# A change to a kernel

A Trainium2 kernel in raw Bass. Each change is traced through the code before it is run; then its result is given, and at the end why.

## The inputs

From the reference program:

~~~python
kernel_name = 'mk_gnn_resnorm_d2_gnn_r16_66db2a'
~~~

The reference program's inputs, by name, type and shape:

~~~text
x: float32 [3125, 256]
src: int32 [100000]
dst: int32 [100000]
edge_type_4: int32 [100000]
L0_gnn_W: float32 [256, 256]
L1_gnn_weights: float32 [4, 4, 256, 256]
L1_gnn_roots: float32 [4, 256, 256]
L1_gnn_biases: float32 [4, 256]
L1_gnn_ln_gamma: float32 [4, 256]
L1_gnn_ln_beta: float32 [4, 256]
~~~

## The kernel

This version passes the check below. Parts that the changes do not touch are left out, as marked.

~~~python
import concourse.bass as bass
from concourse import mybir
from contextlib import ExitStack
def build_program(nc, x, src, dst, etype, w0, weights, roots, biases, gammas, betas, out,
                  h0_table, h_tables, inv_dram, x1_dram, placed_dram):
    f32, f16, i32 = mybir.dt.float32, mybir.dt.float16, mybir.dt.int32
    ALU = mybir.AluOpType
    ACT = mybir.ActivationFunctionType
    AXX = mybir.AxisListType.X
    N, D = x.shape
    E = src.shape[0]
    L, R = weights.shape[0], weights.shape[1]
    P = 128
    NW = -(-N // P)
    TAIL = N - (NW - 1) * P
    NPAD = NW * P
    KT = D // P
    EP = 125
    EC = E // EP
    assert EP * EC == E
    KH, H = 2, 4
    K = 7
    assert KH * (H - 1) < K <= KH * H
    NDE = E * K // NW
    NT = (E - NDE + NW * (P - 1)) // P
    NT += NT % 2
    DT = (NDE + NW * H * (P - 1)) // P
    DT += (NT + DT) % 2
    NTA = NT + DT
    NB = NW * (1 + H)
    ND = NW * H
    HALF = 8
    BODY = 2 * HALF
    MSGS = 16
    RING = MSGS + 4
    WINS = 8
    AW = KH * R * P
    AF = 4
    OH = 4
    HITS = 4
    FB = 22
    FEW = 4
    DA = 5
    NOWHERE = 2 * AW
    assert NOWHERE + AW <= 6 * 512
    done_at = [(j + 1) * NT // NW for j in range(NW)]
    NPS = 4
    SB = 8
    SU = 2 * SB
    SM = 5
    SS = SB - SM
    SR = 2 * SM
    HB = NTA // 2
    WB = NT // 2
    assert HB * 2 == NTA and WB * 2 == NT and HB <= 512 and EC % SU == 0
    CW = 5
    NC = NW // CW
    SLOT = (0, 1, 0, 1, 2)
    CD = CW * D
    EPS = 1e-5
    LOWBITS = 9
    LOW = 1 << LOWBITS
    placed_dram = nc.dram_tensor("placed_rows", (P * NTA, 2), f32, kind="Internal").ap()
    count_dram = nc.dram_tensor("count_blocks", (ND, P, AW), f32, kind="Internal").ap()
    ctx = ExitStack()
    with ctx:
        def sb(name, shape, dt=f32):
            return ctx.enter_context(nc.sbuf_tensor(name, shape, dt))
        def sem(name):
            return ctx.enter_context(nc.semaphore(name))
        ident = sb("ident", [P, P])
        ones = sb("ones", [P, P])
        before = sb("before", [EP, EP])
        iota = sb("iota", [P, R * P])
        iota16 = sb("iota16", [P, NTA], f16)
        g_src = sb("g_src", [P, NT], i32)
        g_rel = sb("g_rel", [P, NT], i32)
        node = sb("node", [P, NT])
        key = sb("key", [P, NT])
        weight = sb("weight", [P, NT])
        win_i = sb("win_i", [1, NT], i32)
        order_i = sb("order_i", [1, NW], i32)
        dis = sb("dis", [P, NW])
        X = sb("X", [P, NW * D])
        arena = sb("arena", [P, 12800 + 6400])
        X1 = arena[:, NW * D:2 * NW * D]
        KA = NW * D // (R * D)
        hcache = arena[:, 0:KA * R * D].rearrange("p (c r d) -> p c r d", c=KA, r=R)
        acc = arena[:, 12800:12800 + NW * D]
        inv_b = arena[:, 0:R * NPAD]
        msg = sb("msg", [P, MSGS, D])
        idx = sb("idx", [P, 2 * SS], i32)
        EM = 32
        emat = sb("emat", [P, EM, P])
        more_blocks = sb("more_blocks", [P, K - AF, R * P])
        blocks = ([emat[:, BODY + k * R:BODY + (k + 1) * R, :].rearrange("p r d -> p (r d)")
                   for k in range(AF)] + [more_blocks[:, k, :] for k in range(K - AF)])
        assert BODY + AF * R <= EM
        found = sb("found", [P, R, P], f16)
        zeros16 = sb("zeros16", [P, R * P], f16)
        d_key = sb("d_key", [P, DT])
# ... lines 102 to 128 left out
        TURNS = (R - 1) * D // 4
        assert DT <= 2 * TURNS and TURNS % FEW == 0
        slots = [msg[:, k, :] for k in range(MSGS)] + [hout[:, CW - 1, k * D:(k + 1) * D]
                                                       for k in range(RING - MSGS)]
        y_win, e_win, x_win = (hout[:, 3, k * D:(k + 1) * D] for k in range(3))
        at = [0]
        def tmp(cols, dt=f32):
            a = arena[0:EP, at[0]:at[0] + cols]
            at[0] += cols
            return a if dt is f32 else a.bitcast(dt)
        src_i, dst_i, typ_i = tmp(EC, i32), tmp(EC, i32), tmp(EC, i32)
        t1_i, t2_i = tmp(EC, i32), tmp(EC, i32)
# ... lines 141 to 148 left out
        HC = EC // 2
        in_halves = (lambda a: a.rearrange("p (h c) -> p h c", h=2))
        EX = EC + SB
        d_hi, record, pos = tmp(EC // 2, f16), tmp(2 * EC), tmp(EC)
# ... lines 153 to 162 left out
        assert SR * NTA // 2 <= 5 * EC + EC // 2 + EC
        cells = emat[0:EP, :, :].rearrange("p a b -> p (a b)").bitcast(f16)
        batch = SB * P
        lane_hot, node_hot = (cells[:, k * 2 * batch:(k + 1) * 2 * batch]
# ... lines 167 to 169 left out
        assert 4 * batch + 2 * SR * P <= 2 * EM * P
        flat = emat[:, :, :].rearrange("p a b -> p (a b)")
        placed = flat[:, 0:2 * NTA].rearrange("p (t v) -> p t v", v=2)
        assert 2 * NTA + NT + DT <= EM * P
# ... lines 174 to 180 left out
        src_hot = [v[:, P * R:P * R + P * KH] for v in pairs]
        assert OH * (P * R + P * KH) // 2 <= BODY * P
        spare = [D, D, D, D, D]
        def small(p, cols, dt=f32, slot=0):
            a = hout[0:p, slot, spare[slot]:spare[slot] + cols]
            spare[slot] += cols
            assert spare[slot] <= R * D
            return a if dt is f32 else a.bitcast(dt)
        after_i = small(1, DT, i32)
        is_new = msg[0:1, 8:12, :].rearrange("p a b -> p (a b)")[:, 0:DT].bitcast(i32)
        turns_i = msg[0:1, 0:8, :].rearrange("p a b -> p (a b)")[:, 0:4 * DT].bitcast(i32)
        after_of, set_of, open_of, shut_of = (
            turns_i.rearrange("p (t v) -> p t v", v=4)[:, :, k] for k in range(4))
        before16 = small(EP, EP // 2 + 1, f16)[:, 0:EP]
        ident16 = small(NB, NB // 2 + 1, f16)[:, 0:NB]
        ident512 = small(NB, NB // 2 + 1, f16)[:, 0:NB]
        one_col = small(EP, NB, f16)[:, 0:2 * NB - 1]
        tot_col = small(NB, 1)
        start_col = small(NB, 1)
        tot_pick = small(NB, NB)
        tot_d = sb("tot_d", [P, 1])
        d_first = sb("d_first", [P, 1])
        top = sb("top", [P, NW])
        n_tiles_i = small(P, NB, i32, slot=2)
        n_tiles = small(P, NB, slot=2)
        d_size = small(P, ND, slot=2)
        d_end = small(P, ND, slot=2)
        d_start = small(P, ND, slot=2)
        d_col = small(ND, 1, slot=2)
        d_pick = small(ND, ND, slot=4)
        size_key = sb("size_key", [P, NW])
        place = sb("place", [P, NW])
        order = sb("order", [P, NW])
        order_step = sb("order_step", [P, NW])
        leaving = sb("leaving", [EP, 2 * SS, 2])
        pick = small(NW, NW, slot=2)
        order_col = sb("order_col", [NW, 1])
        first_col = sb("first_col", [NW, 1])
        t_start = small(P, NB, slot=2)
        t_first = sb("t_first", [P, NW])
        pair_a, pair_b = (msg[:, 4 * k:4 * k + 3, :].rearrange("p a b -> p (a b)")[:, 0:NW * NW]
                          .rearrange("p (w v) -> p w v", w=NW) for k in range(2))
        cnt = sb("cnt", [P, R * NW])
        inv = sb("inv", [P, R * NW])
        inv_t = sb("inv_t", [R * NW, P])
        deg = sb("deg", [P, NW])
        deg1 = sb("deg1", [P, NW])
        deg_s = sb("deg_s", [P, NW])
        psum = ctx.enter_context(nc.psum_tensor("psum", [P, 8 * 512], f32))
        banks = [psum[:, i * 512:(i + 1) * 512] for i in range(8)]
        assert 2 * AW <= 6 * 512 and EC // 2 <= 512
        col_ps = psum[:, 6 * 512:8 * 512].rearrange("p (h c) -> p h c", h=2)[:, :, 0:EC // 2]
        rank_ps = [psum[:, s * 1024:(s + 1) * 1024].rearrange("p (h c) -> p h c", h=2)
                   [:, :, 0:EC // 2] for s in range(2)]
        dense_ps = banks[4:6]
        agg_ps = banks[0:NPS]
        xt_ps = banks[0:2]
        even_ps, odd_ps = banks[6], banks[7]
        win_t_ps, root_ps, win_ps = even_ps, odd_ps, (odd_ps, even_ps)
        w0_ps = (banks[2], banks[3], banks[4])
        sa_ps, sb_ps, cnt_ps, misc_ps, inv_ps = banks[0:2], banks[2:4], banks[4], banks[5], banks[6]
        s_edges = sem("s_edges")
        s_x = sem("s_x")
        s_w0 = sem("s_w0")
        s_w = sem("s_w")
        s_root = sem("s_root")
        s_gb = sem("s_gb")
        s_const = sem("s_const")
        s_pool = sem("s_pool")
        s_dve = sem("s_dve")
        s_tot = sem("s_tot")
        s_base = sem("s_base")
        s_hot = sem("s_hot")
        s_sort_mm = sem("s_sort_mm")
        s_sorted = sem("s_sorted")
        s_inv = sem("s_inv")
        s_inv_t = sem("s_inv_t")
        s_inv_s = sem("s_inv_s")
        s_inv_w = sem("s_inv_w")
        s_inv_b = sem("s_inv_b")
        s_deg = sem("s_deg")
        s_degs = sem("s_degs")
        s_dis = sem("s_dis")
        s_xpad = sem("s_xpad")
        s_tp = sem("s_tp")
        s_xt = sem("s_xt")
        s_hmm = sem("s_hmm")
        s_hev = sem("s_hev")
        s_hw = [sem(f"s_hw{j}") for j in range(CW)]
        s_msg = [sem(f"s_msg{k}") for k in range(RING)]
        s_em = sem("s_em")
        s_mm = sem("s_mm")
        s_acc = sem("s_acc")
        s_min = sem("s_min")
        s_exp = sem("s_exp")
        s_apart = sem("s_apart")
        s_h0 = sem("s_h0")
        s_lane = sem("s_lane")
        s_ab = sem("s_ab")
        s_sq = sem("s_sq")
        s_first = sem("s_first")
        s_nmr = sem("s_nmr")
        s_x1w = sem("s_x1w")
        s_x1 = sem("s_x1")
        s_step = sem("s_step")
        s_var = sem("s_var")
        s_wsd = sem("s_wsd")
        s_xn = sem("s_xn")
        s_xc = sem("s_xc")
        s_tw = sem("s_tw")
# ... lines 291 to 318 left out
        s_hc = sem("s_hc")
        s_dstep = sem("s_dstep")
        s_dense = sem("s_dense")
        s_outn = sem("s_outn")
        s_out = sem("s_out")
        MM0 = BODY
        ACC0 = NPS
        BUF = 2
        SORT0 = SU
        ONE0 = 1
        NFIRST, NSTEP, NFIN = 3, 5, 5
        block = ctx.enter_context(nc.Block())
        def cols(tensor, start, n):
            return tensor[:, bass.ds(start, n)]
        def window_at(eng, j):
            return nc.values_load_multi_w_load_instructions(
                order_i[0:1, bass.ds(j, 1)], engines=[eng], min_val=0, max_val=NW - 1,
                skip_runtime_bounds_check_because="a window's number is below NW")[1][0]
        def dense_tile(j, i):
            d = done_at[j - 1] if j else 0
            return d + 1 + i * 16 // (K * R) if j else 14 + i * 7 // (K * R)
        def put(work, t, step):
            work.setdefault(t, []).append(step)
        def run(work, t):
            for step in work.get(t, ()):
                step()
        def apart(eng):
            eng.sem_inc(s_apart, 1)
        @block.sync
        def _(sp):
# ... lines 349 to 359 left out
            def load_weights(l):
                for k in range(KT):
                    sp.dma_start(w_sb[:, k, :, :],
                                 weights[bass.ds(l, 1), :, k * P:(k + 1) * P, :]
                                 .rearrange("l r p o -> p (l r) o")).then_inc(s_w, 16)
            def load_root(l):
                sp.dma_start(root_sb[:, :, :],
                             roots[bass.ds(l, 1), :, :].rearrange("l (k p) o -> p (l k) o", p=P)
                             ).then_inc(s_root, 16)
                sp.dma_start(bias_sb[:, :], biases[bass.ds(l, 1), :]).then_inc(s_root, 16)
            def load_affine(l):
                for v, to in ((gammas, gamma_sb), (betas, beta_sb)):
                    sp.dma_start(to[:, :], v[bass.ds(l, 1), :].to_broadcast([P, D])
                                 ).then_inc(s_gb, 16)
# ... lines 374 to 394 left out
            def load_cache(q):
                for i in range(K):
                    c = nc.values_load_multi_w_load_instructions(
                        top_i[0:1, i:i + 1], engines=[mybir.EngineType.SP], min_val=0,
                        max_val=NW - 1,
                        skip_runtime_bounds_check_because="a chunk's number is below NW")[1][0]
                    if q == 0:
                        sp.dma_start(hcache0[i], h0_view[bass.ds(c, 1), :, :]
                                     .rearrange("w p o -> (w p) o")).then_inc(s_hc, 16)
                    else:
                        sp.dma_start(hcaches[i], h_views[q % 2][bass.ds(c, 1), :, :, :]
                                     .rearrange("w p r o -> (w p) r o")).then_inc(s_hc, 16)
# ... lines 407 to 414 left out
            for q in range(L + 1):
# ... lines 416 to 428 left out
                def store(j):
                    v = window_at(mybir.EngineType.SP, j)
                    if q == 0:
                        sp.wait_ge(s_xn, j + 1)
                        sp.dma_start(x1_view[bass.ds(v, 1), :, :]
                                     .rearrange("w p d -> (w p) d"),
                                     x_win).then_inc(s_x1w, 16)
                    sp.wait_ge(s_half_out, j * 2 + 2 * (q * NW + 1))
                    sp.dma_start(h_views[(q + 1) % 2][bass.ds(v, 1), :, :, :]
                                 .rearrange("w p r o -> (w p) r o"),
                                 hout[:, 0, :].rearrange("p (r o) -> p r o", r=R)
                                 ).then_inc(s_hs, 16)
                def refill(used, j):
                    for c in range(K):
                        h, k = divmod(c, KH)
                        sp.wait_ge(s_used, used * K + (q * NW * K + c + 1))
                        sp.dma_start(blocks[c].rearrange("p (o k) -> p o k", o=1),
                                     count_dram[bass.ds(j * H + h, 1), :,
                                                k * R * P:(k + 1) * R * P]
                                     .rearrange("o p k -> p o k")
                                     ).then_inc(s_counts[c], 16)
# ... lines 450 to 454 left out
                if q < L:
                    refill(NW - 1, 0)
                    store(NW - 2)
                    store(NW - 1)
            ov = acc.rearrange("p (w d) -> p w d", w=NW)
            sp.wait_ge(s_outn, NW)
            for c in range(NC):
# ... lines 462 to 467 left out
        def _(pool):
# ... lines 469 to 498 left out
            def gather(q, table, rows):
                if q == 0:
                    pool.wait_ge(s_sparse, 1)
                    for j in range(CW):
                        pool.wait_ge(s_hw[j], 16 * NC)
                else:
                    pool.wait_ge(s_hs, (q * NW + ONE0) * 16)
                for t in range(NT):
                    n = q * NT + t
                    if n >= RING:
                        pool.wait_ge(s_mm, MM0 + n + 1 - RING)
                    pool.indirect_dma_start(
                        out=slots[n % RING], out_offset=None, in_=table[:, :],
                        in_offset=bass.IndirectOffsetOnAxis(ap=rows[:, t:t + 1], axis=0)
                    ).then_inc(s_msg[n % RING], 16)
            pool.wait_ge(s_h0, NW)
            pool.memset(acc, 0.0).then_inc(s_acc, ACC0)
            gather(0, h0_table, g_src)
            for q in range(1, L + 1):
                gather(q, h_tables[q % 2], g_rel)
        @block.tensor
        def _(pe):
            pe.wait_ge(s_const, 1)
            pe.sem_inc(s_hmm, BUF)
            def transpose_window(w):
                c, j = divmod(w, CW)
                pe.wait_ge(s_xt, w + (BUF if j == 0 else BUF - 1))
                for k in range(KT):
                    tp = pe.transpose(xt_ps[j % 2][:, k * P:(k + 1) * P],
                                      X[:, w * D + k * P:w * D + (k + 1) * P], ident[:, :])
                tp.then_inc(s_tp, 1)
            def multiply_window(w):
                s = SLOT[w % CW]
                pe.wait_ge(s_xt, w + BUF + 1)
                pe.wait_ge(s_hev, w + BUF - 1)
                for k in range(KT):
                    mm = pe.matmul(w0_ps[s][:, 0:D], xt[:, s, k * P:(k + 1) * P],
                                   w0_sb[:, k, :], start=(k == 0), stop=(k == KT - 1))
                mm.then_inc(s_hmm, 1)
            def column_counts(w, n, first):
                k = first + w
                pe.wait_ge(s_hit, k + 1)
                for h in range(2):
                    mm = pe.matmul(col_ps[0:n, h, :], one_col[:, NB - 1 - w:NB - 1 - w + n],
                                   in_halves(hits[k % HITS])[:, h, :],
                                   start=(w == 0), stop=(w == n - 1))
                mm.then_inc(s_counted, 1)
            def to_all_rows(n, at):
                pe.matmul(misc_ps[:, at:at + n], ones[0:n, :], tot_pick[0:n, 0:n],
                          start=True, stop=True).then_inc(s_base, 1)
            def dense_sums():
                pe.wait_ge(s_tot, 2)
                pe.matmul(misc_ps[0:EP, 0:1], before[:, :], tot_d[0:EP, :],
                          start=True, stop=True).then_inc(s_base, 1)
            def first_product(w):
                if w + 1 < NW:
                    transpose_window(w + 1)
                multiply_window(w)
# ... lines 557 to 589 left out
            def window_transposed(q, n):
                pe.wait_ge(s_xn, n + 1)
                pe.wait_ge(s_ev, n + ONE0)
                for k in range(KT):
                    tp = pe.transpose(win_t_ps[:, k * P:(k + 1) * P],
                                      x_win[:, k * P:(k + 1) * P], ident[:, :])
                tp.then_inc(s_tw, 1)
            def window_product(q, n, h, k):
                if h == 0 and k == 0:
                    pe.wait_ge(s_xe, n + (ONE0 + 1))
                    pe.wait_ge(s_w, (q + 1) * (16 * KT))
                mm = pe.matmul(win_ps[h][:, :], xt[:, 0, k * P:(k + 1) * P],
                               w_sb[:, k, 2 * h:2 * h + 2, :].rearrange("p r o -> p (r o)"),
                               start=(k == 0), stop=(k == KT - 1))
                if k == KT - 1:
                    mm.then_inc(s_half, 1)
            def window_root(q, n, k):
                if k == 0:
                    pe.wait_ge(s_half_out, 2 * n + 1)
                    pe.wait_ge(s_root, (q + 1) * 32)
                pe.matmul(root_ps[:, 0:D], xt[:, 0, k * P:(k + 1) * P], root_sb[:, k, :],
                          start=(k == 0), stop=False)
                if k == KT - 1:
                    pe.matmul(root_ps[:, 0:D], ones[0:1, :], bias_sb[:, :],
                              start=False, stop=True).then_inc(s_hm, 1)
            def window_work(q, work):
                first = 15 if q else 11
                for j in range(NW):
                    n, at0 = q * NW + j, done_at[j] + first
                    put(work, at0, lambda n=n: window_transposed(q, n))
                    for i in range(2 * KT):
                        h, k = divmod(i, KT)
                        put(work, NT if j == NW - 2 else at0 + 4 + i,
                            lambda n=n, h=h, k=k: window_product(q, n, h, k))
                    for k in range(KT):
                        put(work, NT if j == NW - 2 else at0 + 7 + 2 * KT + k,
                            lambda n=n, k=k: window_root(q, n, k))
            def dense_product(q, j, i):
                n, (c, r) = q * NW + j, divmod(i, R)
                if i == 0:
                    pe.wait_ge(s_hc, (q + 1) * (16 * K))
                    if n:
                        pe.wait_ge(s_dense, n)
                if r == 0:
                    pe.wait_ge(s_counts[c], (n + 1) * 16)
                if q:
                    to, first = dense_ps[r // 2][:, r % 2 * D:(r % 2 + 1) * D], r % 2 == 0
                    last = r % 2 == 1
                    rows = hcaches[c][:, r, :]
                else:
                    to, first, rows = dense_ps[0][:, 0:D], r == 0, hcache0[c]
                    last = r == R - 1
                mm = pe.matmul(to, blocks[c][:, r * P:(r + 1) * P], rows,
                               start=(c == 0 and first), stop=(c == K - 1 and last))
                if r == R - 1:
                    mm.then_inc(s_used, 1)
            def aggregate(q):
                if q > 0:
                    pe.wait_ge(s_ev, q * NW + ONE0)
                work = {}
                if q < L:
                    window_work(q, work)
                for j in range(NW):
                    for i in range(K * R):
                        put(work, dense_tile(j, i), lambda j=j, i=i: dense_product(q, j, i))
                for t in range(NT):
                    n = q * NT + t
                    run(work, t)
                    pe.wait_ge(s_em, n + 1)
                    pe.wait_ge(s_msg[n % RING], (n // RING + 1) * 16)
                    pe.wait_ge(s_acc, ACC0 + n + 1 - NPS)
                    pe.matmul(agg_ps[n % NPS][:, 0:D], emat[:, n % BODY, :], slots[n % RING],
                              start=True, stop=True).then_inc(s_mm, 1)
                for late in sorted(work):
                    if late >= NT:
                        run(work, late)
            pe.sem_inc(s_mm, MM0)
            count_edges()
            pe.wait_ge(s_wcol, 1)
            for half in range(2):
                pe.matmul(banks[6 + half][0:1, 0:WB], order_col[:, :],
                          win_ge[:, half * WB:(half + 1) * WB], start=True, stop=True)
            pe.matmul(misc_ps[0:1, 0:DT], ones[0:ND, 0:1], begun_ge, start=True, stop=True
                      ).then_inc(s_wmm, 1)
            pe.wait_ge(s_hev, BUF + NW)
            for w in range(NB):
                rank(w)
            pe.wait_ge(s_rank, NB)
            sums = [(sa_ps[0], HB), (sa_ps[1], HB), (sb_ps[0], HB), (sb_ps[1], HB),
                    (cnt_ps, R * NW)]
            for ps, n in sums:
                mm = pe.matmul(ps[:, 0:n], zeros16[0:EP, 0:P], zeros16[0:EP, 0:n],
                               start=True, stop=False)
            mm.then_inc(s_sort_mm, SORT0)
            with pe.Fori(0, EC // SU) as i:
                for k in range(SU):
                    b, m = divmod(k, SB)
                    n = b * SM + m
                    if m < SM:
                        pe.wait_ge(s_hot, i * SR + (n + 1))
                        pe.wait_ge(s_ab, i * SR + (n + 1))
                        for ps, slot in ((sa_ps, slot_a), (sb_ps, slot_b)):
                            for half in range(2):
                                pe.matmul(ps[half][:, 0:HB], slot[:, n, :],
                                          tile_hot[:, n, half * HB:(half + 1) * HB],
                                          start=False, stop=False)
                    pe.matmul(cnt_ps[:, 0:R * NW], node_hot[:, b, m, :], rw_hot[:, b, m, :],
                              start=False, stop=False).then_inc(s_sort_mm, 1)
            for ps, n in sums:
                mm = pe.matmul(ps[:, 0:n], zeros16[0:EP, 0:P], zeros16[0:EP, 0:n],
                               start=False, stop=True)
            mm.then_inc(s_sorted, 1)
            pe.wait_ge(s_inv, 1)
            pe.transpose(inv_ps[0:R * NW, 0:P], inv[:, :], ident[:, :]).then_inc(s_inv_t, 1)
            pe.wait_ge(s_decoded, 1)
            def begin_set(at):
                return pe.matmul(cols(psum, at, R * P), zeros16[:, 0:P], zeros16[:, :],
                                 start=True, stop=False)
            def end_set(at):
                return pe.matmul(cols(psum, at, 1), zeros16[:, 0:P], zeros16[:, 0:1],
                                 start=False, stop=True)
            def build_counts():
                for c in range(KH):
                    begin_set(NOWHERE + c * R * P)
                    begin_set(c * R * P)
                for t in range(DT):
# ... lines 716 to 726 left out
                    if t:
                        pe.wait_ge(s_free, after & 127)
                        for c in range(KH):
                            mm = end_set(shut + c * R * P if c else shut)
                            if c == KH - 1:
                                mm.then_inc(s_built, 1)
                            begin_set(opened + c * R * P if c else opened)
                        pe.wait_ge(s_built, t)
                    pe.wait_ge(s_oh, t + 1)
                    for c in range(KH):
                        pe.matmul(cols(psum, at + c * R * P if c else at, R * P),
                                  src_hot[t % OH][:, c * P:(c + 1) * P], key_hot[t % OH],
                                  start=False, stop=False)
# ... lines 740 to 749 left out
        def _(act):
# ... lines 751 to 758 left out
            def copy_transpose(c, j):
                act.wait_ge(s_tp, c * CW + (j + 1))
                act.wait_ge(s_hmm, c * CW + (BUF + j - 1))
                act.copy(xt[:, SLOT[j % CW], :], xt_ps[j % CW % 2][:, 0:D]).then_inc(s_xt, 1)
            def copy_chunk(c, last=False):
                for j in range(CW):
                    if not (last and j == CW - 1):
                        copy_transpose(c, j + 1)
                    act.wait_ge(s_hmm, c * CW + (BUF + j + 1))
                    act.copy(cols(acc, c * CD + j * D, D), w0_ps[SLOT[j]][:, 0:D]
                             ).then_inc(s_hev, 1)
            def window_sd(n):
                act.wait_ge(s_var, n + 1)
                act.activation(wsd[:, :], wmv[:, 1:2], ACT.Sqrt, bias=eps_col[:, :]
                               ).then_inc(s_wsd, 1)
            def first_norm(n):
                act.wait_ge(s_nmr, n + 1)
                act.wait_ge(s_x1w, (n + ONE0) * 16)
                act.activation(x_win, y_win, ACT.Identity, bias=wnmr[:, :], scale=wrstd[:, :]
                               ).then_inc(s_xn, 1)
            def window_exp(m):
                act.wait_ge(s_min, m + 1)
                act.activation(e_win, e_win, ACT.Exp).then_inc(s_exp, 1)
            def window_features(n, v):
                act.wait_ge(s_xn, n + 1)
                act.copy(cols(X, v * D, D), x_win).then_inc(s_xc, 1)
            def window_transposed(n):
                act.wait_ge(s_tw, n + 1)
                act.copy(xt[:, 0, :], win_t_ps[:, 0:D]).then_inc(s_xe, 1)
            def window_half_out(n, h):
                act.wait_ge(s_half, 2 * n + h + 1)
                if h == 0:
                    act.wait_ge(s_hs, (n + 1) * 16)
                act.copy(hout[:, 0, 2 * h * D:2 * (h + 1) * D], win_ps[h][:, :]
                         ).then_inc(s_half_out, 1)
            def window_root_out(n, v):
                act.wait_ge(s_hm, n + 1)
                act.copy(cols(acc, v * D, D), root_ps[:, 0:D]).then_inc(s_ev, 1)
            def final_sd(j):
                act.wait_ge(s_fin, j * NFIN + 4)
                act.activation(wsd[:, :], wmv[:, 1:2], ACT.Sqrt, bias=eps_col[:, :]
                               ).then_inc(s_fsd, 1)
            def flush_counts():
                for b in range(ND):
# ... lines 803 to 806 left out
                    if b < ND - 1:
                        act.wait_ge(s_built, ends[b % WINS])
                    else:
                        act.wait_ge(s_built, DT)
                    if b >= 2:
                        act.wait_ge(s_stored[b % 2], b // 2 * (16 * KH))
                    for k in range(KH):
                        bank = banks[b % 2 * KH + k]
                        c = act.copy(blocks[b % 2 * KH + k], bank)
                    c.then_inc(s_free, 1)
# ... lines 817 to 822 left out
            def window_out(n, v):
                for h in range(2):
                    window_half_out(n, h)
                window_root_out(n, v)
            def serve_messages(q, last=False):
                u = None
                for j in range(NW):
# ... lines 830 to 835 left out
                    if last:
                        final_sd(j)
                    else:
                        u = v
                        window_features(n, v)
# ... lines 841 to 843 left out
            def serve_first():
                number = {}
                def normalised(j):
                    number[j] = window_at(mybir.EngineType.Activation, j)
                    first_norm(j)
                    window_features(j, number[j])
                work = {}
                for j in range(NW):
                    at0 = done_at[j] + BODY
                    put(work, at0 + 3, lambda j=j: window_sd(j))
                    put(work, at0 + 8, lambda j=j: normalised(j))
                    put(work, at0 + 12, lambda j=j: window_transposed(j))
                    for h in range(2):
                        put(work, NT + BODY + 4 if j == NW - 2 else at0 + 18 + 2 * h,
                            lambda j=j, h=h: window_half_out(j, h))
                    put(work, NT + BODY + 4 if j == NW - 2 else at0 + 25,
                        lambda j=j: window_root_out(j, number[j]))
                for t0 in range(0, NT, HALF):
                    tiles = range(t0, min(NT, t0 + HALF))
# ... lines 863 to 869 left out
                    for i, t in enumerate(tiles):
                        run(work, t)
                        if t >= BODY:
                            act.wait_ge(s_mm, MM0 + t + 1 - BODY)
                        act.activation(emat[:, t % BODY, :], square[:, i * P:(i + 1) * P],
                                       ACT.Relu, bias=ones[:, 0:1], scale=-1.0).then_inc(s_em, 1)
                for late in sorted(work):
# ... lines 877 to 906 left out
            def scale_rows(c, reused):
                for j in range(CW):
                    if reused:
                        act.wait_ge(s_hw[j], c * 16)
                    act.activation(hout[:, j, 0:D], cols(acc, c * CD + j * D, D), ACT.Copy,
                                   scale=cols(dis, c * CW + j, 1)).then_inc(s_h0, 1)
            scale_rows(0, False)
            with act.Fori(1, NC) as c:
# ... lines 915 to 924 left out
        def _(dve):
            steps = [0]
            def done(ins, more=0):
                steps[0] += 1
                ins.then_inc(s_dve, 1)
                dve.wait_ge(s_dve, more + steps[0])
            dve.wait_ge(s_edges, 48)
            dve.wait_ge(s_const, 1)
# ... lines 933 to 951 left out
            done(dve.memset(one_row, 1.0))
            by_window = (lambda a: a.rearrange("p (w v) -> p w v", v=1)
                         .to_broadcast([P, NW, NW]))
            over_windows = (lambda a: a.rearrange("p (w v) -> p w v", w=1)
                            .to_broadcast([P, NW, NW]))
            def hit_row(of, w, k):
                return dve.tensor_scalar(hits[k % HITS], of, iota[0:EP, w:w + 1], None,
                                         ALU.is_equal)
            def counted_columns(of, n, first):
                for w in range(n):
                    k = first + w
                    if k >= HITS:
                        dve.wait_ge(s_counted, k + 1 - HITS)
                    hit_row(of, w, k).then_inc(s_hit, 1)
                dve.wait_ge(s_counted, first + n)
                for h in range(2):
                    done(dve.tensor_copy(in_halves(in_col)[0:n, h, :], col_ps[0:n, h, :]))
                done(dve.tensor_reduce(tot_col[0:n, :], in_col[0:n, :], AXX, ALU.add))
                done(dve.tensor_scalar(tot_pick[0:n, 0:n], ident[0:n, 0:n], tot_col[0:n, :], None,
                                       ALU.mult))
# ... lines 972 to 1032 left out
            done(dve.tensor_reduce(t_first[:, :], pair_b, AXX, ALU.add))
            halves = (lambda a, h: a.rearrange("p (w h) -> p w h", h=H)[:, :, h])
            for h in range(H):
                dense = n_tiles[:, (1 + h) * NW:(2 + h) * NW]
# ... lines 1037 to 1099 left out
            for half in range(2):
                dve.tensor_copy(win_i[:, half * WB:(half + 1) * WB],
                                banks[6 + half][0:1, 0:WB])
            done(dve.tensor_copy(after_i, misc_ps[0:1, 0:DT]))
            done(dve.memset(is_new[:, 0:1], 0))
# ... lines 1105 to 1119 left out
            def spread(v, t, n, s=SB):
                return (v[:, bass.ds(t, s)].rearrange("p (s n) -> p s n", n=1)
                        .to_broadcast([EP, s, n]))
            def lanes(n, s=SB):
                return (iota16[0:EP, 0:n].rearrange("p (s n) -> p s n", s=1)
                        .to_broadcast([EP, s, n]))
            def lane_part(b, t):
                dve.tensor_tensor(lane_hot[:, b, 0:SM, :], lanes(P, SM),
                                  spread(pos_lo, t, P, SM), ALU.is_equal).then_inc(s_lane, 1)
            def node_part(b, t):
                dve.tensor_tensor(node_hot[:, b, :, :], lanes(P), spread(d_lo, t, P),
                                  ALU.is_equal)
            def window_part(b, t):
                dve.tensor_tensor(rw_hot[:, b, :, :], lanes(R * NW),
                                  spread(rel_win, t, R * NW), ALU.is_equal)
# ... lines 1135 to 1152 left out
            done(dve.tensor_copy(cnt[:, :], cnt_ps[:, 0:R * NW]))
            done(dve.tensor_scalar(inv[:, :], cnt[:, :], 1.0, None, ALU.max))
            dve.reciprocal(inv[:, :], inv[:, :]).then_inc(s_inv, 1)
            done(dve.tensor_reduce(deg[:, :], cnt[:, :].rearrange("p (r w) -> p w r", r=R),
                                   AXX, ALU.add))
# ... lines 1158 to 1170 left out
            def split_values(a, b, c, e):
                done(dve.tensor_scalar(c, b, 0, None, ALU.max))
                done(dve.tensor_scalar(c, c, 7, LOWBITS, ALU.bitwise_and,
                                       ALU.logical_shift_left))
                done(dve.tensor_scalar(e, a, 2, None, ALU.arith_shift_right))
                done(dve.tensor_tensor(c, e, c, ALU.bitwise_or))
                done(dve.tensor_scalar(b, b, 3, None, ALU.arith_shift_right))
                done(dve.tensor_scalar(a, a, 3, None, ALU.bitwise_and))
# ... lines 1179 to 1193 left out
            def sparse_edges():
                a_s, b_s, c_s, e_s = (v[:, 0:NT] for v in (a_i, b_i, c_i, e_i))
                split_values(a_s, b_s, c_s, e_s)
                done(dve.tensor_copy(node[:, :], b_s))
                done(dve.tensor_scalar(neg_node[:, :], node[:, :], -1.0, None, ALU.mult))
                done(dve.tensor_copy(g_src[:, :], c_s))
                dve.scalar_tensor_tensor(g_rel[:, :], a_s, float(NPAD), g_src[:, :],
                                         ALU.mult, ALU.add)
                done(dve.scalar_tensor_tensor(key[:, :], a_s, float(P), node[:, :],
                                              ALU.mult, ALU.add))
                dve.sem_inc(s_sparse, 1)
            inv_v = inv_b.rearrange("p (r w d) -> p r w d", r=R, w=NW)
            key_v = iota[:, :].rearrange("p (r d) -> p r d", r=R)
            def edge_weights(t, w):
                return dve.scalar_tensor_tensor(
                    found[:, :, :], key_v, key[:, t:t + 1],
                    inv_v[:, :, bass.ds(w, 1), :].rearrange("p r w d -> p r (w d)"),
                    ALU.is_equal, ALU.mult, accum_out=weight[:, t:t + 1])
            early = [b * NT // FB + i for b in range(FB) for i in range(WINS)]
            def weights_by(t):
                return max(0, t - OH) * len(early) // (DT - OH)
            for t in range(DT):
                if t >= OH:
                    dve.wait_ge(s_built, t - OH + 1)
                dve.tensor_scalar(src_hot[t % OH], iota16[:, 0:KH * P], d_slot[:, t:t + 1], None,
                                  ALU.is_equal)
                dve.tensor_scalar(key_hot[t % OH], iota16[:, 0:R * P], d_key[:, t:t + 1], None,
                                  ALU.is_equal).then_inc(s_oh, 1)
                if t == OH - 1:
                    sparse_edges()
                    dve.wait_ge(s_inv_b, 16)
                for k in range(weights_by(t), weights_by(t + 1)):
                    if k % WINS == 0:
                        _, wins = nc.values_load_multi_w_load_instructions(
                            win_i[0:1, early[k]:early[k] + WINS],
                            engines=[mybir.EngineType.DVE], min_val=0, max_val=NW - 1,
                            skip_runtime_bounds_check_because="a tile's window is below NW")
                    if k:
                        dve.wait_ge(s_weight, k)
                    edge_weights(early[k], wins[k % WINS]).then_inc(s_weight, 1)
            dve.wait_ge(s_weight, len(early))
            def edge_matrix(q, t):
                n = q * NT + t
                dve.tensor_scalar(emat[:, n % BODY, :], iota[:, 0:P], node[:, t:t + 1],
                                  weight[:, t:t + 1], ALU.is_equal, ALU.mult).then_inc(s_em, 1)
            def add_tiles(q, work):
                for t in range(NT):
                    n = q * NT + t
                    if t % WINS == 0:
                        _, wins = nc.values_load_multi_w_load_instructions(
                            win_i[0:1, t:min(NT, t + WINS)],
                            engines=[mybir.EngineType.DVE], min_val=0, max_val=NW - 1,
                            skip_runtime_bounds_check_because="a tile's window is below NW")
                    w = wins[t % WINS]
                    dve.wait_ge(s_acc, ACC0 + n)
                    if q == 0:
                        if t not in early:
                            edge_weights(t, w)
                    elif t + HALF < NT:
                        edge_matrix(q, t + HALF)
                    dve.wait_ge(s_mm, MM0 + n + 1)
                    a = cols(acc, w * D, D)
                    dve.tensor_tensor(a, a, agg_ps[n % NPS][:, 0:D], ALU.add).then_inc(s_acc, 1)
                    if t + 1 in work:
                        work[t + 1]()
                for at in sorted(work):
                    if at > NT:
                        work[at]()
            def first_work(n, v):
                def after(i):
                    dve.wait_ge(s_first, n * NFIRST + i)
                def scaled():
                    dve.wait_ge(s_acc, ACC0 + done_at[n])
                    dve.wait_ge(s_xc, n + ONE0)
                    dve.scalar_tensor_tensor(y_win, cols(acc, v * D, D), cols(dis, v, 1),
                                             cols(X, v * D, D), ALU.mult, ALU.add
                                             ).then_inc(s_first, 1)
                def partial():
                    after(1)
                    dve.bn_stats(wstats[:, :], y_win).then_inc(s_first, 1)
                def variance():
                    after(2)
                    apart(dve)
                    dve.bn_aggr(wmv[:, :], wstats[:, :]).then_inc(s_var, 1)
                def inverse():
                    dve.wait_ge(s_wsd, n + 1)
                    dve.reciprocal(wrstd[:, :], wsd[:, :]).then_inc(s_first, 1)
                    after(3)
                    dve.wait_ge(s_var, n + 1)
                    dve.scalar_tensor_tensor(wnmr[:, :], wmv[:, 0:1], -1.0, wrstd[:, :],
                                             ALU.mult, ALU.mult).then_inc(s_nmr, 1)
                return {0: scaled, 1: partial, 2: variance, 6: inverse}
            def window_work(q, j, v):
                m = (q - 1) * NW + j
                n = q * NW + j
                a, x_old = cols(acc, v * D, D), cols(X, v * D, D)
                mean_, var_in = wmv[:, 0:1], wstats[:, :]
                def step(ins):
                    ins.then_inc(s_step, 1)
                def after(i):
                    dve.wait_ge(s_step, m * NSTEP + i)
                def partial():
                    dve.wait_ge(s_acc, ACC0 + q * NT + done_at[j])
                    step(dve.bn_stats(var_in, a))
                def variance():
                    after(1)
                    apart(dve)
                    dve.bn_aggr(wmv[:, :], var_in).then_inc(s_var, 1)
                def inverse():
                    dve.wait_ge(s_wsd, n + 1)
                    step(dve.reciprocal(wrstd[:, :], wsd[:, :]))
                def centre():
                    dve.wait_ge(s_gb, q * 32)
                    dve.wait_ge(s_var, n + 1)
                    step(dve.scalar_tensor_tensor(y_win, a, mean_, gamma_sb[:, :],
                                                  ALU.subtract, ALU.mult))
                def scale():
                    after(3)
                    step(dve.scalar_tensor_tensor(y_win, y_win, wrstd[:, :], beta_sb[:, :],
                                                  ALU.mult, ALU.add))
                def negative():
                    after(4)
                    dve.tensor_scalar(e_win, y_win, 0.0, None, ALU.min).then_inc(s_min, 1)
                def elu():
                    dve.wait_ge(s_exp, m + 1)
                    step(dve.scalar_tensor_tensor(y_win, y_win, 0.0, e_win, ALU.max, ALU.add))
                def residual():
                    after(5)
                    dve.wait_ge(s_xc, n + ONE0)
                    dve.wait_ge(s_xe, n + ONE0)
                    dve.scalar_tensor_tensor(x_win, y_win, -1.0, x_old, ALU.add, ALU.add
                                             ).then_inc(s_xn, 1)
                work = {0: partial, 1: variance, 4: inverse, 5: centre, 6: scale,
                        7: negative, 10: elu, 11: residual}
                if q < L:
                    return work
                def own(i):
                    dve.wait_ge(s_fin, j * NFIN + i)
                def sum_of_layers():
                    after(5)
                    dve.scalar_tensor_tensor(e_win, y_win, -1.0, x_old, ALU.add, ALU.add
                                             ).then_inc(s_fin, 1)
                    own(1)
                    dve.wait_ge(s_x1, 16)
                    dve.tensor_tensor(x_win, e_win, cols(X1, v * D, D), ALU.add
                                      ).then_inc(s_fin, 1)
                def final_variance():
                    own(2)
                    dve.bn_stats(var_in, x_win).then_inc(s_fin, 1)
                    own(3)
                    apart(dve)
                    dve.bn_aggr(wmv[:, :], var_in).then_inc(s_fin, 1)
                def final_inverse():
                    dve.wait_ge(s_fsd, j + 1)
                    dve.reciprocal(wrstd[:, :], wsd[:, :]).then_inc(s_fin, 1)
                def final_norm():
                    own(5)
                    dve.tensor_scalar(a, x_win, mean_, wrstd[:, :], ALU.subtract, ALU.mult
                                      ).then_inc(s_outn, 1)
                work.update({11: sum_of_layers, 13: final_variance, 16: final_inverse,
                             17: final_norm})
                return work
            def dense_added(q, j):
                n, v = q * NW + j, window_at(mybir.EngineType.DVE, j)
                a = cols(acc, v * D, D)
                dve.wait_ge(s_used, (n + 1) * K)
                dve.wait_ge(s_acc, ACC0 + q * NT + done_at[j] - DA)
                if q == 0:
                    dve.tensor_tensor(a, a, dense_ps[0][:, 0:D], ALU.add).then_inc(s_dense, 1)
                else:
                    for r in range(R):
                        if r:
                            dve.wait_ge(s_dstep, (n - NW) * (R - 1) + r)
                        s = dve.scalar_tensor_tensor(
                            a, dense_ps[r // 2][:, r % 2 * D:(r % 2 + 1) * D],
                            cols(inv, v + r * NW, 1), a, ALU.mult, ALU.add)
                        s.then_inc(s_dstep if r < R - 1 else s_dense, 1)
                dve.wait_ge(s_dense, n + 1)
            def window_steps(q):
                parts = {}
                def begun(j):
                    v = window_at(mybir.EngineType.DVE, j)
                    parts[j] = window_work(q, j, v) if q else first_work(j, v)
                    parts[j][0]()
                steps = {}
                after = sorted(window_work(q, 0, 0) if q else first_work(0, 0))
                for j in range(NW):
                    steps[done_at[j] - DA] = lambda j=j: dense_added(q, j)
                    for i in after:
                        steps[done_at[j] + i] = ((lambda j=j: begun(j)) if i == 0 else
                                                 (lambda j=j, i=i: parts[j][i]()))
                return steps
            def messages(q):
                if q > 0:
                    for t in range(HALF):
                        edge_matrix(q, t)
                    dve.wait_ge(s_ev, q * NW + ONE0)
                add_tiles(q, window_steps(q))
            for q in range(L + 1):
                messages(q)
_INS = ['x', 'src', 'dst', 'edge_type_4', 'L0_gnn_W', 'L1_gnn_weights', 'L1_gnn_roots',
        'L1_gnn_biases', 'L1_gnn_ln_gamma', 'L1_gnn_ln_beta']
def kernel(**inputs):
    import numpy as _np
    import concourse.bacc as _bacc
    from concourse.bass_utils import run_bass_kernel_spmd as _run
    f32 = mybir.dt.float32
    nc = _bacc.Bacc("TRN2", target_bir_lowering=False, num_devices=1)
    arrays, args = {}, []
    for name in _INS:
        a = _np.ascontiguousarray(inputs[name])
        arrays[f"in_{name}_dram"] = a
        args.append(nc.dram_tensor(f"in_{name}_dram", a.shape, mybir.dt.from_np(a.dtype),
                                   kind="ExternalInput").ap())
    n, d = inputs['x'].shape
    r = inputs['L1_gnn_weights'].shape[1]
    rows = -(-n // 128) * 128
    out = nc.dram_tensor("out_0_dram", (n, d), f32, kind="ExternalOutput").ap()
    h0_table = nc.dram_tensor("h0_table", (rows, d), f32, kind="Internal").ap()
    h_tables = [nc.dram_tensor(f"h_table{i}", (r * rows, d), f32, kind="Internal").ap()
                for i in range(2)]
    inv_dram = nc.dram_tensor("inv_dram", (r * rows // 128, 128), f32, kind="Internal").ap()
    x1_dram = nc.dram_tensor("x1_dram", (rows, d), f32, kind="Internal").ap()
    tiles = (inputs['src'].shape[0] + (rows // 128) * 127) // 128
    placed = nc.dram_tensor("placed_dram", (128 * tiles, 2), f32, kind="Internal").ap()
    build_program(nc, *args, out, h0_table, h_tables, inv_dram, x1_dram, placed)
    res = _run(nc, [arrays], core_ids=[0])
    return res.results[0]["out_0_dram"]
~~~

## The check

Each version is built for the chip and then run in the instruction-level simulator with its race detector on. The run must end, and the outputs must be finite and agree with the reference within bounds. A version can fail by a data race, a semaphore race, a deadlock, NaN or inf, wrong values, a read of memory that it has not written, or a refusal by the build. The simulator fills memory that was never written with NaN and refuses most reads of bytes that still belong to an earlier tile. The race detector takes semaphore waits and drains, with what follows from them, as order. Queue order serves between TensorE's matmuls and transposes, except in the row-tile case below; on another engine it does not order a compute instruction's write after an earlier compute instruction's read, whatever the distance. It also counts as data races, when nothing orders them, two engines on one PSUM bank and 32-partition quadrant, reads included; two matmuls from different row tiles of one tiling mode into one bank and quadrant; and two Pool instructions in which different Q7 cores both read or both write the same 16 partitions, the cores being counted from each operand's start partition. A wait on an engine's compute instruction covers its earlier compute instructions. Most reads of SBUF or PSUM bytes last written under another tensor's name are refused, padding included.

## Change 1, to the kernel above

~~~diff
--- before.py
+++ after.py
@@ -44,7 +44,7 @@
     NOWHERE = 2 * AW
     assert NOWHERE + AW <= 6 * 512
     done_at = [(j + 1) * NT // NW for j in range(NW)]
-    NPS = 4
+    NPS = 8
     SB = 8
     SU = 2 * SB
     SM = 5
@@ -233,7 +233,7 @@
         rank_ps = [psum[:, s * 1024:(s + 1) * 1024].rearrange("p (h c) -> p h c", h=2)
                    [:, :, 0:EC // 2] for s in range(2)]
         dense_ps = banks[4:6]
-        agg_ps = banks[0:NPS]
+        agg_ps = [banks[k % 4][:, k // 4 * D:(k // 4 + 1) * D] for k in range(NPS)]
         xt_ps = banks[0:2]
         even_ps, odd_ps = banks[6], banks[7]
         win_t_ps, root_ps, win_ps = even_ps, odd_ps, (odd_ps, even_ps)
@@ -658,7 +658,7 @@
                     pe.wait_ge(s_em, n + 1)
                     pe.wait_ge(s_msg[n % RING], (n // RING + 1) * 16)
                     pe.wait_ge(s_acc, ACC0 + n + 1 - NPS)
-                    pe.matmul(agg_ps[n % NPS][:, 0:D], emat[:, n % BODY, :], slots[n % RING],
+                    pe.matmul(agg_ps[n % NPS], emat[:, n % BODY, :], slots[n % RING],
                               start=True, stop=True).then_inc(s_mm, 1)
                 for late in sorted(work):
                     if late >= NT:
@@ -1253,7 +1253,7 @@
                         edge_matrix(q, t + HALF)
                     dve.wait_ge(s_mm, MM0 + n + 1)
                     a = cols(acc, w * D, D)
-                    dve.tensor_tensor(a, a, agg_ps[n % NPS][:, 0:D], ALU.add).then_inc(s_acc, 1)
+                    dve.tensor_tensor(a, a, agg_ps[n % NPS], ALU.add).then_inc(s_acc, 1)
                     if t + 1 in work:
                         work[t + 1]()
                 for at in sorted(work):
~~~

### Trace

1. The diff, hunk by hunk.
 - `NPS = 4` becomes 8. It feeds `ACC0 = NPS`, the PE wait `ACC0 + n + 1 - NPS`, the index `n % NPS`, and every DVE wait on `s_acc`.
 - `agg_ps` becomes eight slices: slot k lies in bank k % 4, columns (k // 4)·D to (k // 4 + 1)·D.
 - The matmul target and the DVE operand drop `[:, 0:D]`, since the slices already have width D.

2. Shapes. Each slot of `hout` holds R·D columns, `w_sb[:, k, 2*h:2*h+2, :]` is written to a full 512-column bank (`win_ps[h][:, :]`), and `dense_ps[r // 2][:, r % 2 * D:(r % 2 + 1) * D]` puts two D slices in one bank. With arena 12800 = 2·NW·D and 6400 = NW·D, D = 256 gives NW = 25, agreeing with CW = 5. Two slices of 256 fp32 fill 512 columns, one bank. Slot 4 is bank 0 columns 256:512. The shapes are legal, and no SBUF grows.

3. Semaphore values. `pool.memset(acc, 0.0).then_inc(s_acc, ACC0)` now adds 8. ACC0 − NPS stays 0, so PE waits `s_acc >= n + 1`. For n = 0: needs 1, met by the memset's 8. For n = 7: needs 8, met by the memset alone. For n = 8: needs 9, the memset plus add 0, which read slot 0. Slot reuse is covered. Every DVE wait has ACC0 added, so these keep their meaning: `ACC0 + n` before add n, `ACC0 + done_at[n]`. An increment of 8 by Pool is a plain compute increment.

4. Does the larger window let PE and DVE into one bank at once? Before, matmul n used bank n % 4 and waited for add n − 4, the last reader of that bank. Now matmul n uses bank n % 4 (8 slots over 4 banks: (n % 8) % 4 = n % 4) but waits only for `s_acc >= n + 1`, that is, add n − 8 complete.

5. Trip by hand, q = 0. Matmul 4 goes to bank 0, columns 256:512; its waits are `s_em >= 5`, `s_msg[4] >= 16` and `s_acc >= 5`, the last met by the memset. Add 0 reads bank 0 columns 0:256 after `s_mm >= MM0 + 1`. Nothing printed makes matmul 4 wait for add 0 or add 0 wait for matmul 4. The same bank and all four quadrants are touched (128 partitions), one a TensorE write and the other a VectorE read. The PSUM page in the Trainium skill says that pairing collides even on disjoint columns of a bank, and the check counts it as a data race.

6. Can another wait close the pair? `s_em` in q = 0 comes from ACT, up to 16 tiles ahead (`act.wait_ge(s_mm, MM0 + t + 1 - BODY)` starts at t >= BODY, a PE count). ACT's lines feeding `square` are partly left out (`serve_first`), and the trace takes it that they concern messages and weights. In q > 0 the DVE itself issues `edge_matrix(q, t + HALF)`: the matrix for tile t + 8 is issued after `dve.wait_ge(s_acc, ACC0 + n)`, within trip t. So matmul t + 8 is behind add t − 1, which covers distance 9, not 4. For a middle trip q = 1, t = 100: matmul 104 needs s_em for tile 104, issued in trip 96, after add 95. Add 100 is not ordered before it. `s_msg` comes from Pool, whose gathers wait on `s_mm` at RING = 20, a PE count. None carries add n − 4.

7. The other direction: does add n follow only matmul n? `dve.wait_ge(s_mm, MM0 + n + 1)` covers matmul n and earlier, nothing later. Matmul n + 4 is free to run during add n. Window work on PE puts waits such as `s_hm` chains at some tiles, but in an ordinary stretch between windows nothing stands between n and n + 4.

8. Remaining places. Two matmuls in one bank use `start=True, stop=True` over disjoint columns. The later `start` clears only has_written bits, and each group is finished in one instruction, so data survive. Both use the full 128 rows, so no row tiles differ. The upper columns of banks 0 to 3 are used by the sorting sums, `build_counts` and w0 products earlier; the flush is in partly unseen lines, but the PE reaches aggregate late and `s_acc` waits for the memset behind `s_h0`. `dense_ps` holds banks 4 and 5, windows 6 and 7, so no new overlap there. Tail after q: `s_ev` at the next layer and `s_acc` counts carry across, ACC0 + q·NT unchanged in meaning. No deadlock arises, since every wait is weakened.

9. Weighing. Values would still be correct in the byte sense, as slices are disjoint. The one fault is matmul n + 4 writing bank n % 4 with add n reading it, unordered from the first tiles. The detector takes waits as order, so it should be reported whatever the timing. Forecast: a data race on a PSUM bank.

Verdict before the run: it fails with a data race (chance of passing: 4 in 100).

### Result

The version failed with a data race.

~~~text
PsumBankConflict: PSUM bank conflict (core 0): DVE READ(psum) and the earlier PE WRITE(psum) both use PSUM bank 0, partitions 0-31, and nothing orders them: the earlier instruction is PE instruction #5884 and engine DVE is only synchronized with PE instructions through #5880.
Prior Instruction I-30706 :  PE Matmult wait:S[s_acc]>=5 out=[dt.float32@psum_set+256:[[4096, 128], [1, 256]]] in=[dt.float32@msg_set+1024:[[4096, 128], [1, 256]], dt.float32@emat_set+512:[[4096, 128], [1, 128]]] start_tensor_calc=True stop_tensor_calc=True tile_size=(128, 128) tile_position=(0, 0)  update:S[s_mm]++1
Current Instruction I-59735 : DVE TensorTensor out=[dt.float32@arena_set:R[DVE_tmp_59742][[19200, 128], [1, 256]]] in=[dt.float32@arena_set:R[DVE_tmp_59742][[19200, 128], [1, 256]], dt.float32@psum_set:[[4096, 128], [1, 256]]] op=AluOpType.add  update:S[s_acc]++1
~~~

## Trying a fix

Steps 4, 5 and 7 found this: PE #5884, waiting for `s_acc` at 5 and writing at psum+256, is matmul 4 in bank 0; the DVE add reads columns 0:256 there and knows PE only through #5880, matmul 0. A repair that keeps all eight slots in use has to order both directions.

~~~diff
--- before.py
+++ after.py
@@ -234,5 +234,5 @@
                    [:, :, 0:EC // 2] for s in range(2)]
         dense_ps = banks[4:6]
-        agg_ps = [banks[k % 4][:, k // 4 * D:(k // 4 + 1) * D] for k in range(NPS)]
+        agg_ps = [banks[k // 2][:, k % 2 * D:(k % 2 + 1) * D] for k in range(NPS)]
         xt_ps = banks[0:2]
         even_ps, odd_ps = banks[6], banks[7]
@@ -658,5 +658,5 @@
                     pe.wait_ge(s_em, n + 1)
                     pe.wait_ge(s_msg[n % RING], (n // RING + 1) * 16)
-                    pe.wait_ge(s_acc, ACC0 + n + 1 - NPS)
+                    pe.wait_ge(s_acc, ACC0 + n + 2 - n % 2 - NPS)
                     pe.matmul(agg_ps[n % NPS], emat[:, n % BODY, :], slots[n % RING],
                               start=True, stop=True).then_inc(s_mm, 1)
@@ -1252,5 +1252,5 @@
                     elif t + HALF < NT:
                         edge_matrix(q, t + HALF)
-                    dve.wait_ge(s_mm, MM0 + n + 1)
+                    dve.wait_ge(s_mm, MM0 + n + 2 - n % 2)
                     a = cols(acc, w * D, D)
                     dve.tensor_tensor(a, a, agg_ps[n % NPS], ALU.add).then_inc(s_acc, 1)
~~~

Slots 2p and 2p + 1 share a bank. An even add now waits for both matmuls of its pair; an even matmul waits for both adds of the pair eight tiles back, and the odd one follows it. All eight slots stay in use. The new risk is a deadlock or a pair cut by a layer: NT is even, and the printed PE work before matmul n + 1 needs only DVE steps made before add n. Left-out lines keep a small doubt. Chance of passing: 90 in 100.

The patched version passed the check.

The run confirms that both waits close the race without a deadlock; the patched version was not run on a chip. The patch cures the fault and keeps all eight slots. An even matmul now waits for add n − 7 instead of n − 8, and an even add gives up overlapping the next tile's matmul, which writes its bank. The two waits and the slot map were tested only together. The forecast left a doubt over left-out lines.

## Why change 1 failed

The deciding rule, one bank and quadrant for two engines, stands in the check and in the Trainium skill's PSUM page, which measured a TensorE write beside a VectorE read colliding even on disjoint columns, with wrong data and status 1004. Before the change each slot had a bank to itself, so the slot's wait also protected the bank. A chip would be harmed whenever the two overlap in time; not run here.

The trace in hindsight. Step 5 decided it, with the very pair and the wait value 5 that the message shows. Three side remarks of steps 7 and 8 are false.

- Step 7, "waits such as `s_hm` chains": the printed PE lines only increment `s_hm`; ACT's `window_root_out` waits on it.
- Step 8, upper columns used by "w0 products": these write `w0_ps[s][:, 0:D]`, the lower 256 columns, in banks 2, 3 and 4.
- Step 8, "every wait is weakened": only the PE wait on `s_acc` is; DVE's waits keep their meaning, as step 3 found.

Step 6 guessed wrongly at ACT's left-out lines when it said they "concern messages and weights": those in `serve_first` feed `square`, from which ACT makes the matrices in `emat`. The result settles the doubt over the left-out lines for matmul 4: nothing ordered it against the read. Step 8 also rested on unseen flush lines; the patched version passed with them as they are.

To carry over. When accumulator slots are multiplied by splitting PSUM banks, check that the writer's wait covers the last reader of the whole bank and quadrant, and that each reader waits for every write let into its bank and quadrant, since disjoint columns do not keep TensorE and VectorE apart.
